# A change to a kernel

A Trainium2 kernel in raw Bass. Each change is traced through the code before it is run; then its result is given, and at the end why.

## The inputs

The reference program's inputs, by name, type and shape:

~~~text
x: float32 [16, 100, 512]
ctx_2048: float32 [16, 361, 512]
mask_1xSxS2_ff0: float32 [1, 100, 361]
L0_attn_w_q: float32 [512, 512]
L0_attn_w_k: float32 [512, 512]
L0_attn_w_v: float32 [512, 512]
L0_attn_w_o: float32 [512, 512]
L0_xattn_Wq: float32 [512, 2048]
L0_xattn_bq: float32 [2048]
L0_xattn_Wk: float32 [512, 512]
L0_xattn_bk: float32 [512]
L0_xattn_Wv: float32 [512, 512]
L0_xattn_bv: float32 [512]
L0_xattn_Wo: float32 [2048, 512]
L0_xattn_qn_w: float32 [128]
L0_xattn_kn_w: float32 [128]
L0_ffn_router_w: float32 [512, 8]
L0_ffn_router_b: float32 [8]
L0_ffn_expert_w: float32 [8, 512, 512]
L0_ffn_expert_b: float32 [8, 512]
L0_ffn_proj_w: float32 [512, 512]
L0_ffn_proj_b: float32 [512]
L0_ffn_norm_w: float32 [512]
~~~

## The kernel

This version passes the check below. Parts that the changes do not touch are left out, as marked.

~~~python
from collections import namedtuple
from contextlib import ExitStack
import concourse.bass as bass
from concourse import mybir
F32 = mybir.dt.float32
F32R = mybir.dt.float32r
U32 = mybir.dt.uint32
BF16 = mybir.dt.bfloat16
I32 = mybir.dt.int32
ALU = mybir.AluOpType
ACT = mybir.ActivationFunctionType
AX = mybir.AxisListType
P = 128
B, S, D = 16, 100, 512
DC = D // P
# ... lines 16 to 20 left out
GB, HB = 4, 4
GT = GB * S
# ... lines 23 to 25 left out
XG = XH // XKV
# ... lines 27 to 40 left out
def wait(eng, sem, value):
    if not isinstance(value, int) or value > 0:
        eng.wait_ge(sem, value)
# ... lines 44 to 55 left out
Head = namedtuple("Head", "bank bk_s bk_in Wkh Wkl Wvh Wvl ctxr ctxh ctxl pieces w_raw w_hi w_lo ctx_in ctx_hi ctx_lo k_done")
def cross_attention_head(nc, sem, bank, bk_s, stage, Wk, Wv):
    with ExitStack() as alias:
        def sb(name, shape, dt=F32R):
            return alias.enter_context(nc.sbuf_tensor(name, shape, dt))
        Wkh, Wkl, Wvh, Wvl = [sb(f"b_{k}", [P, DC, D]) for k in ("Wkh", "Wkl", "Wvh", "Wvl")]
        ctxr = sb("b_ctxr", [P, 2, DC, KT], F32)
        ctxh, ctxl = sb("b_ctxh", [P, KC, DC, KT]), sb("b_ctxl", [P, KC, DC, KT])
    pieces = [(w[:, c:c + 2], stage[:, c // 2], h[:, c:c + 2], l[:, c:c + 2])
              for w, h, l in ((Wk, Wkh, Wkl), (Wv, Wvh, Wvl)) for c in range(0, DC, 2)]
    return Head(bank, bk_s, sem("b_bk_in"), Wkh, Wkl, Wvh, Wvl, ctxr, ctxh, ctxl, pieces, [sem("b_w_raw0"), sem("b_w_raw1")], sem("b_w_hi"), sem("b_w_lo"),
                [sem("ctx_in0"), sem("ctx_in1")], sem("ctx_hi"), sem("ctx_lo"), sem("k_done"))
def first_key_bank(bank, c):
    return bank[(0, 1, 7)[c]]
def self_attention_phase(nc, sem, head, ctxT, bk, x_nat, xT, w_q, w_k, w_v, w_o, Wq, bq, qn_w, kn_w, causal, ident, ident_s, qwork, x1_d, q_d, rs_d):
    with ExitStack() as ctx:
        def sb(name, shape, dt=F32):
            return ctx.enter_context(nc.sbuf_tensor(name, shape, dt))
        wq_s = sb("a_wq", [P, DC, D])
        wk_s = sb("a_wk", [P, DC, D])
        wvh, wvl = sb("a_wvh", [P, DC, D], F32R), sb("a_wvl", [P, DC, D], F32R)
        x1Th, x1Tl = [sb("a_x1Th0", [P, DC, GT], F32R), None], [sb("a_x1Tl0", [P, DC, GT], F32R), None]
        xs = sb("a_xs", [S, D])
        v_s = sb("a_v", [S, D])
        with nc.sbuf_tensor("a_stage", [P, 2, DC, D], F32) as stage:
            pass
        x1Th[1], x1Tl[1] = sb("a_x1Th1", [P, DC, GT], F32R), sb("a_x1Tl1", [P, DC, GT], F32R)
        qb = sb("a_qb", [P, 2, GB, XG, S])
        causal_s = sb("a_causal", [S, S])
        half_s = sb("a_half", [P, 1])
        rms_eps_s = sb("a_rms_eps", [P, 1])
        ln_eps_s = sb("a_ln_eps", [P, 1])
        carry = sb("a_carry", [S, SR + 1])
        qkw_s = sb("a_qkw", [P, 4])
        bq_s = sb("a_bq", [P, XH])
        woh, wol = sb("a_woh", [P, DC, D], F32R), sb("a_wol", [P, DC, D], F32R)
        Wqh, Wql = sb("a_Wqh", [P, 4, DC, D], F32R), sb("a_Wql", [P, 4, DC, D], F32R)
        pcarry = sb("a_pcarry", [P, 1])
        with nc.sbuf_tensor("b_head_raw", [P, 2, 2, D], F32) as head_raw:
            pass
        xTr = sb("a_xTr", [P, DC, 2 * S])
        xTh, xTl = sb("a_xTh", [P, DC, 2 * S], F32R), sb("a_xTl", [P, DC, 2 * S], F32R)
        qTs, kTs, kTn = [sb(f"a_{k}", [P, DC, 2 * S]) for k in ("qTs", "kTs", "kTn")]
        probs = sb("a_probs", [S, SR, DC, S])
        nmax = sb("a_nmax", [S, SH])
        psums = sb("a_psums", [S, SR, DC])
        rinv = sb("a_rinv", [S, SR, DC])
        pT = sb("a_pT", [S, SR, DC, S])
        oTh, oTl = sb("a_oTh", [P, DC, S], F32R), sb("a_oTl", [P, DC, S], F32R)
        x1_s = sb("a_x1", [S, D])
        stat = sb("a_stat", [S, 6])
        mv = sb("a_mv", [S, 2])
        rstd = sb("a_rstd", [S, 1])
        qrs = sb("a_qrs", [P, GT])
        qsq, ones_s = qwork
        bank = head.bank
        s_bank = bank[0:SR]
        consts, w_raw, w_hi, w_lo = sem("a_consts"), [sem("a_w_raw0"), sem("a_w_raw1")], sem("a_w_hi"), sem("a_w_lo")
        wq_in, wk_in = [[sem(f"a_{w}_in{m}") for m in range(DC)] for w in ("wq", "wk")]
        causal_in, bq_in = sem("causal_in"), sem("bq_in")
        half_set, qkw_set, ones_set = sem("a_half_set"), sem("a_qkw_set"), sem("a_ones_set")
        xT_in, x_in, xT_hi, xT_lo = sem("xT_in"), sem("x_in"), sem("xT_hi"), sem("xT_lo")
        qs_done, ks_done, qs_ev = sem("qs_done"), sem("ks_done"), sem("qs_ev")
        kn_ev, ks_ev = sem("kn_ev"), sem("ks_ev")
        sc_done, t_rdy, p_rdy = sem("sc_done"), sem("t_rdy"), sem("p_rdy")
        pt_done, pt_ev, v_done, v_ev = sem("pt_done"), sem("pt_ev"), sem("v_done"), sem("v_ev")
        rinv_set, pn_rdy = sem("rinv_set"), sem("pn_rdy")
        oT_done, oT_hi, oT_lo, y_done = sem("oT_done"), sem("oT_hi"), sem("oT_lo"), sem("y_done")
        ysum, stat_set, mv_set, rstd_set, x1_rdy = sem("ysum"), sem("stat_set"), sem("mv_set"), sem("rstd_set"), sem("x1_rdy")
        x1T_done, x1T_hi, x1T_lo = sem("x1T_done"), sem("x1T_hi"), sem("x1T_lo")
        qx_done, q_ev, sq_set = sem("qx_done"), sem("q_ev"), sem("sq_set")
        ss_done, ln_set, qrs_set = sem("ss_done"), sem("ln_set"), sem("qrs_set")
        x1_out, q_out, rs_out = sem("x1_out"), [sem("q_out0"), sem("q_out1")], sem("rs_out")
        pieces = [(w_v, wvh[:], wvl[:]), (w_o, woh[:], wol[:])]
        pieces += [(Wq[n], Wqh[:, n], Wql[:, n]) for n in range(4)]
        NPAIR = B // 2
        NQ = B // GB * XH
        TAIL = HB * (B - GB) - 1
        def heads(i):
            return [m if m >= 0 else None for m in range(HB * (i - GB) - 1, HB * (i - GB) + HB - 1)]
# ... lines 136 to 144 stand in the diff
            def store_four(u):
                group, kv = u // XKV, u % XKV
                sp.wait_ge(q_ev, XG * u + XG)
                for b in range(GB):
                    sp.dma_start(q_d[(GB * group + b) * XKV + kv], qb[:, u % 2, b].rearrange("p h t -> p (h t)")).then_inc(q_out[u % 2], 16)
                sp.wait_ge(qrs_set, u + 1)
                for r in range(XG):
                    dst = rs_d[GB * group:GB * (group + 1), kv, r, :].unsqueeze(0)
                    sp.dma_start(dst, qrs[r * SHD:r * SHD + 1, :].rearrange("p (b t) -> p b t", b=GB)).then_inc(rs_out, 16)
            def store_heads(ms):
                for m in ms:
                    if m is not None and m % XG == XG - 1:
                        store_four(m // XG)
            sp.dma_start(xTr[:], xT[0]).then_inc(xT_in, 16)
            sp.dma_start(causal_s[:], causal).then_inc(causal_in, 16)
            for dst, src, loaded in ((wk_s, w_k, wk_in), (wq_s, w_q, wq_in)):
                for m in range(DC):
                    sp.dma_start(dst[:, :, m * P:(m + 1) * P], src[:, :, m * P:(m + 1) * P]).then_inc(loaded[m], 16)
            sp.dma_start(qkw_s[:, 0:1], qn_w).then_inc(consts, 16)
            sp.dma_start(qkw_s[:, 1:2], kn_w).then_inc(consts, 16)
            sp.dma_start(ident_s[:], ident).then_inc(consts, 16)
            sp.dma_start(stage[:, 0], pieces[0][0]).then_inc(w_raw[0], 16)
            sp.dma_start(xs[:], x_nat[0]).then_inc(x_in, 16)
            sp.dma_start(stage[:, 1], pieces[1][0]).then_inc(w_raw[1], 16)
            sp.dma_start(bq_s[:], bq).then_inc(bq_in, 16)
            for i in range(B):
                if i % 2 == 0 and i // 2 + 1 < NPAIR:
                    sp.wait_ge(xT_lo, i // 2 + 1)
                    if i == 0:
                        sp.wait_ge(qs_done, 2)
                    sp.dma_start(xTr[:], xT[i // 2 + 1]).then_inc(xT_in, 16)
                if i >= 1:
                    sp.wait_ge(x1_rdy, i)
                    sp.dma_start(x1_d[i - 1], x1_s[:]).then_inc(x1_out, 16)
                    sp.wait_ge(ysum, i)
                    sp.dma_start(xs[:], x_nat[i]).then_inc(x_in, 16)
                if i == 0:
                    for n in range(2, len(pieces)):
                        sp.wait_ge(w_lo, n - 1)
                        sp.dma_start(stage[:, n % 2], pieces[n][0]).then_inc(w_raw[n % 2], 16)
                store_heads(heads(i))
            sp.dma_start(head.bk_s[:], bk.partition_broadcast(KT)).then_inc(head.bk_in, 16)
            sp.wait_ge(v_done, B)
            for n in range(2):
                sp.dma_start(head_raw[:, n], head.pieces[n][0]).then_inc(head.w_raw[n], 16)
            sp.wait_ge(x1_rdy, B)
            sp.dma_start(x1_d[B - 1], x1_s[:]).then_inc(x1_out, 16)
            sp.wait_ge(oT_done, B)
            sp.wait_ge(qx_done, XH * (B // GB - 1))
            for n in range(2):
                sp.dma_start(head.ctxr[:, n], ctxT[n]).then_inc(head.ctx_in[n], 16)
            for m in range(TAIL, NQ):
                if m % XG == XG - 1:
                    store_four(m // XG)
                for n in range(2):
                    if m == KV_FRAME[n] + 3:
                        sp.wait_ge(head.w_lo, n + 1)
                        sp.dma_start(head_raw[:, n], head.pieces[2 + n][0]).then_inc(head.w_raw[n], 16)
                if m == CTX_FRAME[0] + 3:
                    sp.wait_ge(head.ctx_lo, 1)
                    sp.dma_start(head.ctxr[:, 0], ctxT[2]).then_inc(head.ctx_in[0], 16)
            sp.wait_ge(x1_out, 16 * B)
            sp.wait_ge(rs_out, 16 * NQ)
            for slot in q_out:
                sp.wait_ge(slot, 16 * GB * NQ // XG // 2)
        @block.tensor
        def _(pe):
            def project(pair, w, ms, loaded):
# ... lines 213 to 218 stand in the diff
                        mm = pe.matmul(p_bank(pair, is_q, m // 2)[:, m % 2 * 2 * S:(m % 2 + 1) * 2 * S],
                                       lhsT=w[:, c, m * P:(m + 1) * P], rhs=xTr[:, c, :], start=c == 0, stop=c == DC - 1)
                    if m % 2:
                        mm.then_inc(qs_done if is_q else ks_done, 1)
            def query_head(m):
                group, kv, cols = m // XH, m // XG % XKV, slice(m % XG * XHD, (m % XG + 1) * XHD)
                if m % XH == 0:
                    pe.wait_ge(x1T_lo, GB * (group + 1))
                if group == 0 and m % XG == 0:
# ... lines 228 to 244 stand in the diff
                                   start=True, stop=True)
                mm.then_inc(ss_done, 1)
            def transpose_x1(b):
                pe.wait_ge(x1_rdy, b + 1)
                for c in range(DC):
                    mm = pe.transpose(bank[6][:, c * S:(c + 1) * S], x1_s[:, c * P:(c + 1) * P], ident_s[0:S, 0:S])
                mm.then_inc(x1T_done, 1)
            def context_keys(c):
                pe.wait_ge(head.ctx_lo, c + 1)
                pe.wait_ge(head.w_lo, 2)
                product3(pe, first_key_bank(bank, c)[0:KT, :], lambda i: head.ctxh[:, c, i, :], lambda i: head.ctxl[:, c, i, :],
                         lambda i: head.Wkh[:, i, :], lambda i: head.Wkl[:, i, :], range(DC)).then_inc(head.k_done, 1)
            project(0, wk_s, range(DC), wk_in)
            project(0, wq_s, range(DC), wq_in)
            pe.wait_ge(consts, 48)
            for i in range(B):
                pair, par = i // 2, i % 2
                m = heads(i)
                pe.wait_ge(qs_ev, 2 * (pair + 1))
                pe.wait_ge(ks_ev, pair + 1)
                if par == 1 and pair + 1 < NPAIR:
                    pe.wait_ge(kn_ev, 2 * (pair + 2))
                cols = slice(par * S, (par + 1) * S)
                for c in range(DC):
                    for r in range(SR):
                        mm = pe.matmul(s_bank[r][0:S, c * S:(c + 1) * S], lhsT=qTs[r * SHD:(r + 1) * SHD, c, cols],
                                       rhs=kTs[r * SHD:(r + 1) * SHD, c, cols], start=True, stop=True)
                        if c == DC - 1:
                            mm.then_inc(sc_done, 1)
                if m[0] is not None:
                    query_head(m[0])
                pe.wait_ge(xT_lo, pair + 1)
                if i == 0:
                    keep_busy(pe, bank[6][:, 0:P], ident_s, 8)
                    pe.wait_ge(w_lo, 1)
                else:
                    pe.wait_ge(oT_lo, i)
                product3(pe, bank[7][0:S, :], lambda c: xTh[:, c, cols], lambda c: xTl[:, c, cols],
                         lambda c: wvh[:, c, :], lambda c: wvl[:, c, :], range(2), last=False)
                if i > GB:
                    transpose_x1(i - 1)
                product3(pe, bank[7][0:S, :], lambda c: xTh[:, c, cols], lambda c: xTl[:, c, cols],
# ... lines 287 to 295 stand in the diff
                        keep_busy(pe, bank[6][:, 0:P], ident_s, 4 if r else 8)
                    pe.wait_ge(pn_rdy, 4 * i + r + 1)
                    for c in range(DC):
# ... lines 299 to 304 stand in the diff
                for c in range(DC):
                    for r in range(SR):
                        h = SR * c + r
# ... lines 308 to 327 stand in the diff
            query_head(t)
            keep_busy(pe, bank[3][:, 0:P], ident_s, 8)
            transpose_x1(B - 1)
            keep_busy(pe, bank[3][:, 0:P], ident_s, 8)
            for m in range(t + 1, NQ):
                query_head(m)
                if m % XG == 0:
                    square_sums(m // XG - 1)
            context_keys(0)
            square_sums(NQ // XG - 1)
            context_keys(1)
            context_keys(2)
        @block.scalar
        def _(act):
            def split_hi(n):
                act.wait_ge(w_raw[n % 2], 16 * (n // 2 + 1))
                act.activation(pieces[n][1], stage[:, n % 2], ACT.Copy).then_inc(w_hi, 1)
            def context_weights_hi(n):
                act.wait_ge(head.w_raw[n % 2], 16 * (n // 2 + 1))
                act.activation(head.pieces[n][2], head_raw[:, n % 2], ACT.Copy).then_inc(head.w_hi, 1)
            def scaled_q(pair, half):
                act.wait_ge(qs_done, 2 * pair + half + 1)
                act.activation(qTs[:, 2 * half:2 * half + 2].rearrange("p c t -> p (c t)"), p_bank(pair, True, half)[:, 0:4 * S], ACT.Copy,
                               scale=float(SHD) ** -0.5).then_inc(qs_ev, 1)
            def split_xT(pair):
                act.wait_ge(xT_in, 16 * (pair + 1))
                act.activation(xTh[:], xTr[:], ACT.Copy).then_inc(xT_hi, 1)
            def exponent(i, r):
                act.wait_ge(t_rdy, 4 * i + r + 1)
                for c in range(DC):
                    h = r * DC + c
                    e = act.activation(probs[:, r, c, :], probs[:, r, c, :], ACT.Exp, scale=-1.0,
                                       bias=nmax[:, h:h + 1], accum_out=psums[:, r, c:c + 1])
                e.then_inc(p_rdy, 1)
            def probs_T(i, r):
                act.wait_ge(pt_done, 4 * i + r + 1)
                act.activation(pT[:, r].rearrange("k c t -> k (c t)"), s_bank[r][0:S, 0:DC * S], ACT.Copy).then_inc(pt_ev, 1)
            def rows_hi(b):
                par = b // GB % 2
                act.wait_ge(x1T_done, b + 1)
                if b == GB:
                    act.wait_ge(w_lo, len(pieces))
                if b % GB == 0 and b >= 2 * GB:
                    act.wait_ge(qx_done, XH * (b // GB - 1))
                act.activation(x1Th[par][:, :, b % GB * S:(b % GB + 1) * S],
                               bank[6][:, 0:DC * S].rearrange("p (c t) -> p c t", c=DC), ACT.Copy).then_inc(x1T_hi, 1)
            def head_squares(m):
                if m is None:
                    return
                act.wait_ge(q_ev, m + 1)
                if m >= SQ:
                    act.wait_ge(ss_done, (m - SQ) // XG + 1)
                act.activation(qsq[:, m % SQ], q_bank(m)[:, 0:GT], ACT.Square, bias=bq_s[:, m % XH:m % XH + 1]).then_inc(sq_set, 1)
            def roots(u):
                act.wait_ge(ss_done, u + 1)
                wait(act, rs_out, 16 * XG * u)
                act.activation(qrs[:], ss_bank(u)[:, 0:GT], ACT.Ln, bias=rms_eps_s[:, 0:1]).then_inc(ln_set, 1)
                act.wait_ge(ln_set, u + 1)
                act.activation(qrs[:], qrs[:], ACT.Exp, scale=-0.5).then_inc(qrs_set, 1)
            act.preload_act_table_set("natural_log_exp_and_others")
            split_xT(0)
            scaled_q(0, 0)
            scaled_q(0, 1)
            split_hi(0)
            split_hi(1)
            act.wait_ge(half_set, 3)
            act.wait_ge(bq_in, 16)
            for i in range(B):
                pair, par = i // 2, i % 2
                m = heads(i)
                exponent(i, 0)
                exponent(i, 1)
                if i >= 1:
                    rows_hi(i - 1)
                head_squares(m[0])
                exponent(i, 2)
                exponent(i, 3)
                if i == 1:
# ... lines 406 to 416 stand in the diff
                act.activation(oTh[:].rearrange("p c t -> p (c t)"), bank[7][:, 0:DC * S], ACT.Copy).then_inc(oT_hi, 1)
# ... lines 418 to 426 stand in the diff
                    split_hi(4)
                head_squares(m[3])
            t = TAIL
            head_squares(t)
            rows_hi(B - 1)
            for m in range(t + 1, NQ):
                head_squares(m)
                if m % XG == 0:
                    roots(m // XG - 1)
                if m in KV_FRAME:
                    context_weights_hi(KV_FRAME.index(m))
            roots(NQ // XG - 1)
        @block.vector
        def _(dve):
            def split_lo(n):
                dve.wait_ge(w_hi, n + 1)
                dve.tensor_tensor(pieces[n][2], stage[:, n % 2], pieces[n][1].bitcast(F32),
                                  ALU.subtract).then_inc(w_lo, 1)
            def context_weights_lo(n):
                dve.wait_ge(head.w_hi, n + 1)
                dve.tensor_tensor(head.pieces[n][3], head_raw[:, n % 2], head.pieces[n][2].bitcast(F32),
                                  ALU.subtract).then_inc(head.w_lo, 1)
            def copy_k(pair, half):
                dve.wait_ge(ks_done, 2 * pair + half + 1)
                dve.tensor_copy(kTn[:, 2 * half:2 * half + 2].rearrange("p c t -> p (c t)"),
                                p_bank(pair, False, half)[:, 0:4 * S]).then_inc(kn_ev, 1)
            def split_xT(pair):
                dve.wait_ge(xT_hi, pair + 1)
                dve.tensor_tensor(xTl[:], xTr[:], xTh[:].bitcast(F32), ALU.subtract).then_inc(xT_lo, 1)
            def masked(i, r):
                dve.wait_ge(sc_done, 4 * i + r + 1)
                dve.memset(carry[:, r:r + 1], 0.0)
                for c in range(DC):
                    h = r * DC + c
                    t = dve.tensor_tensor_reduce(out=probs[:, r, c, :], in0=s_bank[r][0:S, c * S:(c + 1) * S],
                                                 in1=causal_s[:], scale=-1.0, scalar=BIG, op0=ALU.add,
                                                 op1=ALU.min, accum_out=nmax[:, h:h + 1])
                t.then_inc(t_rdy, 1)
            def invert_sums(i, r):
                dve.wait_ge(p_rdy, 4 * i + r + 1)
                dve.reciprocal(rinv[:, r], psums[:, r]).then_inc(rinv_set, 1)
            def residual(b):
                wait(dve, x1_out, 16 * b)
                dve.wait_ge(x_in, 16 * (b + 1))
                dve.wait_ge(y_done, b + 1)
                dve.tensor_tensor(x1_s[:], bank[6][0:S, :], xs[:], ALU.add).then_inc(ysum, 1)
            def statistics(b):
                dve.wait_ge(ysum, b + 1)
                dve.bn_stats(stat[:], x1_s[:]).then_inc(stat_set, 1)
                dve.wait_ge(stat_set, b + 1)
                dve.memset(carry[:, SR:SR + 1], 0.0)
                dve.bn_aggr(mv[:], stat[:]).then_inc(mv_set, 1)
            def apply_norm(b):
                dve.wait_ge(rstd_set, 2 * (b + 1))
                dve.tensor_scalar(x1_s[:], x1_s[:], mv[:, 0:1], rstd[:, 0:1], ALU.subtract, ALU.mult).then_inc(x1_rdy, 1)
            def rows_lo(b):
                par, cols = b // GB % 2, slice(b % GB * S, (b % GB + 1) * S)
                dve.wait_ge(x1T_hi, b + 1)
                dve.tensor_tensor(x1Tl[par][:, :, cols], bank[6][:, 0:DC * S].rearrange("p (c t) -> p c t", c=DC),
                                  x1Th[par][:, :, cols].bitcast(F32), ALU.subtract).then_inc(x1T_lo, 1)
            def queries(m):
                if m is None:
                    return
                u = m // XG
                dve.wait_ge(qx_done, m + 1)
                if m == 0:
                    dve.wait_ge(w_lo, len(pieces))
                if m % XG == 0:
                    wait(dve, q_out[u % 2], 16 * GB * (u // 2))
                dve.tensor_scalar(qb[:, u % 2, :, m % XG, :], q_bank(m)[:, 0:GT].rearrange("p (b t) -> p b t", b=GB),
                                  bq_s[:, m % XH:m % XH + 1], qkw_s[:, 3:4], ALU.add, ALU.mult).then_inc(q_ev, 1)
            dve.memset(half_s[:], -0.5).then_inc(half_set, 1)
            dve.memset(rms_eps_s[:], XHD * RMS_EPS).then_inc(half_set, 1)
            dve.memset(ln_eps_s[:], LN_EPS).then_inc(half_set, 1)
            split_xT(0)
            copy_k(0, 0)
            copy_k(0, 1)
            dve.wait_ge(causal_in, 16)
            dve.wait_ge(consts, 48)
            dve.tensor_tensor(qkw_s[:, 2:3], qkw_s[:, 0:1], qkw_s[:, 1:2], ALU.mult).then_inc(qkw_set, 1)
            dve.wait_ge(qkw_set, 1)
            dve.tensor_scalar(qkw_s[:, 3:4], qkw_s[:, 2:3], float(XHD) ** 0.5, None, ALU.mult).then_inc(qkw_set, 1)
            dve.memset(ones_s[:], 1.0).then_inc(ones_set, 1)
            split_lo(0)
            split_lo(1)
            dve.wait_ge(bq_in, 16)
            dve.wait_ge(qkw_set, 2)
            for i in range(B):
                pair, par = i // 2, i % 2
                m = heads(i)
                if i >= 1:
                    residual(i - 1)
                masked(i, 0)
                if i >= 1:
                    statistics(i - 1)
                masked(i, 1)
                if i >= 1:
                    apply_norm(i - 1)
                masked(i, 2)
                invert_sums(i, 0)
                masked(i, 3)
                queries(m[0])
                invert_sums(i, 1)
                if i >= 1:
                    rows_lo(i - 1)
                if i == 1:
# ... lines 533 to 538 stand in the diff
                    split_lo(5)
                queries(m[1])
                queries(m[2])
                dve.wait_ge(oT_hi, i + 1)
                dve.tensor_tensor(oTl[:].rearrange("p c t -> p (c t)"), bank[7][:, 0:DC * S],
# ... lines 544 to 552 stand in the diff
                    split_lo(3)
                queries(m[3])
            t = TAIL
            residual(B - 1)
            statistics(B - 1)
            apply_norm(B - 1)
            queries(t)
            rows_lo(B - 1)
            for m in range(t + 1, NQ):
                queries(m)
                if m in KV_FRAME:
                    context_weights_lo(KV_FRAME.index(m))
        @block.gpsimd
        def _(pool):
            def keys_in_place(pair):
                pool.wait_ge(kn_ev, 2 * (pair + 1))
                pool.tensor_tensor(pcarry[:], half_s[:, 0:1], half_s[:, 0:1], ALU.add)
                pool.tensor_scalar(kTs[:].rearrange("p c t -> p (c t)"), kTn[:].rearrange("p c t -> p (c t)"), 1.0, 1.0,
                                   ALU.mult, ALU.mult).then_inc(ks_ev, 1)
            def split_context(c):
                pool.wait_ge(head.ctx_in[c % 2], 16 * (c // 2 + 1))
                pool.tensor_scalar(head.ctxh[:, c], head.ctxr[:, c % 2], 1.0, 1.0, ALU.mult, ALU.mult).then_inc(head.ctx_hi, 1)
                pool.wait_ge(head.ctx_hi, c + 1)
                pool.tensor_tensor(head.ctxl[:, c], head.ctxr[:, c % 2], head.ctxh[:, c].bitcast(F32),
                                   ALU.subtract).then_inc(head.ctx_lo, 1)
            def normalise(i, r):
                pool.wait_ge(rinv_set, 4 * i + r + 1)
                pool.tensor_tensor(probs[:, r], probs[:, r], rinv[:, r].unsqueeze(2).to_broadcast([S, DC, S]),
                                   ALU.mult).then_inc(pn_rdy, 1)
            def row_root(b):
                pool.wait_ge(mv_set, b + 1)
                pool.tensor_tensor(rstd[:], mv[:, 1:2], ln_eps_s[0:S, :], ALU.add).then_inc(rstd_set, 1)
                pool.wait_ge(rstd_set, 2 * b + 1)
                pool.tensor_tensor(rstd[:], rstd[:], half_s[0:S, 0:1], ALU.pow).then_inc(rstd_set, 1)
            pool.wait_ge(half_set, 3)
            keys_in_place(0)
            for i in range(B):
                pair, par = i // 2, i % 2
                if i >= 1:
                    row_root(i - 1)
                normalise(i, 0)
                normalise(i, 1)
                normalise(i, 2)
                normalise(i, 3)
                if par == 1 and pair + 1 < NPAIR:
                    pool.wait_ge(sc_done, 4 * i + 4)
                    keys_in_place(pair + 1)
            t = TAIL
            row_root(B - 1)
            for m in range(t + 1, NQ):
                if m - 1 in CTX_FRAME:
                    split_context(CTX_FRAME.index(m - 1))
def cross_attention_phase(nc, sem, head, stage, ctxT, Wo, bv, mask, ident_s, router_w, router_b, route_c, expert_w, Ehl, x1_d, q_d, rs_d, x2_d):
    with ExitStack() as ctx:
        def sb(name, shape, dt=F32):
            return ctx.enter_context(nc.sbuf_tensor(name, shape, dt))
        first_pieces = expert_alias(nc, expert_w, Ehl, PRE, "b")
        Wkh, Wkl, Wvh, Wvl, ctxr, ctxh, ctxl = head.Wkh, head.Wkl, head.Wvh, head.Wvl, head.ctxr, head.ctxh, head.ctxl
        sb("b_head_w", [P, 4, DC, D])
        sb("b_head_r", [P, 2, DC, KT])
        for k in range(2):
            sb(f"b_head_c{k}", [P, KC, DC, KT])
        junk = sb("b_junk", [KT, XKV * XHD])
        kn = sb("b_kn", [KT, 2, XKV * XHD])
        mask_s = sb("b_mask", [S, SE])
        bk_s = head.bk_s
        bv_s = sb("b_bv", [P, XKV])
        half_s = sb("b_half", [P, XG])
        rms_eps_s = sb("b_rms_eps", [P, XG])
        ln_eps_s = sb("b_ln_eps", [P, 1])
        carry = sb("b_carry", [S, XG + 1])
        pcarry = sb("b_pcarry", [P, 16])
        Woh, Wol = sb("b_Woh", [P, XH, D], F32R), sb("b_Wol", [P, XH, D], F32R)
        with nc.sbuf_tensor("b_q_raw", [P, 2, 2, XG * S], F32) as q_raw:
            pass
        q_s = sb("b_q", [P, 2, 2, XG * S], F32R)
        kss, krs = sb("b_kss", [KT, KC, XKV]), sb("b_krs", [KT, KC, XKV])
        with nc.sbuf_tensor("b_equal", [S, (B - 1) * E * E], F32) as equal_s:
            pass
        kTh = sb("b_kTh", [P, 2, XKV, SEP + 1], F32R)
# ... lines 633 to 642 left out
        bank = head.bank
        s_bank, t_bank, o_bank, kv_bank, y_bank = bank[0:2], bank[2:4], bank[4], bank[5:7], bank[7]
# ... lines 645 to 682 left out
        def key_bank(jn, c):
            return first_key_bank(bank, c) if isinstance(jn, int) and jn == 0 else kv_bank[KEY_BANK[c]]
# ... lines 685 to 690 left out
        def _(sp):
            def load_ctx(jn, c):
                if c == 0:
                    wait(sp, ctx_lo, 3 * jn)
# ... lines 695 to 698 left out
            def load_q(n, slot, free):
                wait(sp, s_done, free)
# ... lines 701 to 709 left out
            def body(j, par):
                first, last, past = kinds(j)
                if not past:
# ... lines 713 to 734 left out
                    wait(sp, ysum, j)
# ... lines 736 to 750 left out
        def _(pe):
            def scores(j, s, h, par):
# ... lines 753 to 756 left out
                wait(pe, t_rdy, 16 * j + 4 * s + h - 1)
                q = [q_s[:, s % 2, k, h * S:(h + 1) * S] for k in range(2)]
                k_ = [kTh[:, par, s, 0:SEQ], kTl[:, par, s, 0:SEQ]]
                product3(pe, s_bank[h % 2][0:S, 0:SEQ], lambda c: q[0], lambda c: q[1],
                         lambda c: k_[0], lambda c: k_[1], range(1)).then_inc(s_done, 1)
            def transpose_probs(n, s, c):
                if c == 0:
                    pe.wait_ge(p_rdy, 4 * n + 4)
                    wait(pe, pt_lo, 3 * n)
# ... lines 766 to 771 left out
            def values_product(n, kv, j):
# ... lines 773 to 775 left out
                wait(pe, o_lo, n)
# ... lines 777 to 784 left out
            def keys(jn, c, chunks=range(DC)):
                if chunks[0] == 0:
                    pe.wait_ge(ctx_lo, 3 * jn + c + 1)
                    if c < 2:
                        wait(pe, v_lo, 3 * (jn - 1) + c + 2)
                    elif not (isinstance(jn, int) and jn == 0):
# ... lines 791 to 806 left out
            def output(j, kv, heads=range(XG)):
                if heads[0] == 0:
                    pe.wait_ge(o_lo, 4 * j + kv + 1)
                if kv == 0 and heads[0] == 0:
                    wait(pe, ysum, j)
# ... lines 812 to 837 left out
            def body(j, par):
                first, last, past = kinds(j)
                for s in range(1 if past else 4):
                    n, before = 4 * j + s, not (first and s == 0)
# ... lines 842 to 849 left out
                    for h in range(3):
                        if now:
                            scores(j, s, h, par)
                        if first and s == 1 and h == 0:
                            keep_busy(pe, kv_bank[0][:, 0:P], ident_s, 16)
                        if before:
# ... lines 856 to 861 left out
                    if now:
                        scores(j, s, 3, par)
# ... lines 864 to 881 left out
                    if before and not (first and s == 2):
# ... lines 883 to 896 left out
                elif first:
# ... lines 898 to 900 left out
        def _(act):
# ... lines 902 to 904 left out
            def keys_hi(jn, c, par):
                act.wait_ge(kt_done, 3 * jn + c + 1)
                act.activation(kTh[:, par, :, c * KT:(c + 1) * KT],
# ... lines 908 to 924 left out
            def x2_transposed(b):
                act.wait_ge(rt_done, b + 1)
                wait(act, lg_done, b)
# ... lines 928 to 941 left out
            def body(j, par):
                first, last, past = kinds(j)
                for s in range(1 if past else 4):
                    n, before, now = 4 * j + s, not (first and s == 0), not past
                    for h in range(3):
                        if before:
# ... lines 948 to 958 left out
                    if before:
# ... lines 960 to 969 left out
                    if s in (2, 3) and not last:
                        keys_hi(j + 1, s - 2, 1 - par)
                    if s == 3 and not last:
                        keys_hi(j + 1, 2, 1 - par)
# ... lines 974 to 977 left out
        def _(dve):
# ... lines 979 to 982 left out
            def key_squares(jn, c):
# ... lines 984 to 987 left out
                wait(dve, k_ss, 3 * jn + c)
# ... lines 989 to 1000 left out
            def keys_lo(jn, c, par):
                dve.wait_ge(kt_hi, 3 * jn + c + 1)
                cols = slice(c * KT, (c + 1) * KT)
                dve.tensor_tensor(kTl[:, par, :, cols],
                                  kv_bank[KEY_T_BANK[c]][:, 0:XKV * KT].rearrange("d (k t) -> d k t", k=XKV),
                                  kTh[:, par, :, cols].bitcast(F32), ALU.subtract).then_inc(kt_lo, 1)
# ... lines 1007 to 1046 left out
            def body(j, par):
                first, last, past = kinds(j)
                for s in range(1 if past else 4):
                    n, before, now = 4 * j + s, not (first and s == 0), not past
                    for h in range(3):
# ... lines 1052 to 1055 left out
                        if s == 3 and h == 0 and not last:
                            keys_lo(j + 1, 0, 1 - par)
                        if before:
# ... lines 1059 to 1081 left out
                    if before:
# ... lines 1083 to 1090 left out
                    if s == 3 and not last:
                        keys_lo(j + 1, 1, 1 - par)
                        keys_lo(j + 1, 2, 1 - par)
# ... lines 1094 to 1114 left out
            def add_up(tmp, b0, b1, before):
                n = b1 - b0
                equal, above = [a.rearrange("p (b e f) -> p b e f", e=E, f=E) for a in tmp]
                dve.wait_ge(rk, before + 1)
                dve.tensor_tensor(equal, equal, tri_s.rearrange("p (a b) -> p a b", a=E).unsqueeze(1).to_broadcast([S, n, E, E]),
                                  ALU.mult).then_inc(rk, 1)
                dve.wait_ge(rk, before + 3)
                dve.tensor_tensor(above, above, equal, ALU.add).then_inc(rk, 1)
                dve.wait_ge(rk, before + 4)
# ... lines 1124 to 1146 left out
        def _(pool):
            def carry_wait(k):
                pool.tensor_tensor(pcarry[:, k:k + 1], half_s[:, 0:1], half_s[:, 0:1], ALU.add)
            def split_ctx(jn, c):
                pool.wait_ge(ctx_in[c % 2], ctx_loads(jn, c))
                wait(pool, v_done, 3 * (jn - 1) + c + 1)
# ... lines 1153 to 1181 left out
            def body(j, par):
# ... lines 1183 to 1216 left out
def expert_alias(nc, expert_w, split, count, phase):
    pieces = []
    with ExitStack() as raw:
        low = []
        for e in range(count):
            raw.enter_context(nc.sbuf_tensor(f"{phase}_Eskip{e}", [P, DC, D], F32))
            low.append(raw.enter_context(nc.sbuf_tensor(f"{phase}_Eraw{e}", [P, DC, D], F32)))
    return [split_piece(expert_w[e], low[e], split[:, e], k) for e in range(count) for k in range(2)]
def split_piece(src, raw, hl, k):
    half = slice(2 * k, 2 * k + 2)
    return [src[:, half]] + [a[:, half].rearrange("p c d -> p (c d)") for a in (raw, hl[:, 0], hl[:, 1])]
# ... lines 1228 to 1235 left out
def feed_forward_phase(nc, sem, bank, stage, rank_set, x2_out, x2_d, y_d, pick_d, expert_w, Ehl, expert_b, proj_w, proj_b, norm_w,
# ... lines 1237 to 1239 left out
    with ExitStack() as ctx:
        def sb(name, shape, dt=F32):
            return ctx.enter_context(nc.sbuf_tensor(name, shape, dt))
        with ExitStack() as tail:
            def tl(name, shape, dt=F32):
                return tail.enter_context(nc.sbuf_tensor(name, shape, dt))
# ... lines 1246 to 1264 left out
        with ExitStack() as early:
            def rt(name, shape):
                return early.enter_context(nc.sbuf_tensor(name, shape, F32))
# ... lines 1268 to 1289 left out
        t_bank, h_bank, p_bank = bank[0:2], bank[2:4], bank[2:4]
        in_bank, all_bank, tok_bank = bank[5:8]
# ... lines 1292 to 1356 left out
        def _(pe):
# ... lines 1358 to 1378 left out
            for j in range(NJ):
# ... lines 1380 to 1383 left out
                wait(pe, h_rdy, j - 1)
# ... lines 1385 to 1406 left out
            for t in range(NT):
# ... lines 1408 to 1412 left out
                wait(pe, u_rdy, t - 1)
# ... lines 1414 to 1422 left out
        def _(act):
# ... lines 1424 to 1431 left out
            def slots_hi(j):
                act.wait_ge(gt_done, j + 1)
                wait(act, h_done, j - 1)
                act.activation(xgh[:, j % 2].rearrange("p c t -> p (c t)"), t_bank[j % 2][:], ACT.Copy).then_inc(g_hi, 1)
            slots_hi(0)
            for j in range(NJ):
# ... lines 1438 to 1442 left out
                wait(act, y_out[j % 2], 16 * (j // 2))
# ... lines 1444 to 1454 left out
            def combined_hi(t):
                n = rows(t)
                act.wait_ge(ct_done, t + 1)
                wait(act, p_done, t - 1)
# ... lines 1459 to 1488 left out
        def _(dve):
# ... lines 1490 to 1588 left out
            for j in range(NJ):
# ... lines 1590 to 1597 left out
                wait(dve, y_rdy, j - 1)
# ... lines 1599 to 1663 left out
        def _(pool):
# ... lines 1665 to 1667 left out
            def gather_slots(j):
                wait(pool, gt_done, j - 2 * NG + 1)
# ... lines 1670 to 1716 left out
def build(nc, args, out):
# ... lines 1718 to 1724 left out
    def early_sem(name):
        first.append(nc.alloc_semaphore(name=name))
        return first[-1]
    with ExitStack() as ctx:
        def sem(name):
            return ctx.enter_context(nc.semaphore(name))
# ... lines 1731 to 1738 left out
        bank = [ctx.enter_context(nc.psum_tensor(f"bank{k}", [P, 512], F32)) for k in range(8)]
        head = cross_attention_head(nc, sem, bank, bk_s, stage, a["Wk"], a["Wv"])
# ... lines 1741 to 1748 left out
        feed_forward_phase(nc, sem, bank, stage, rank_set, x2_out, x2_d, y_d, pick_d, a["expert_w"], Ehl, a["expert_b"], a["proj_w"],
# ... lines 1750 to 1807 left out
~~~

## The check

Each version is built for the chip and then run in the instruction-level simulator with its race detector on. The run must end, and the outputs must be finite and agree with the reference within bounds. A version can fail by a data race, a semaphore race, a deadlock, NaN or inf, wrong values, a read of memory that it has not written, or a refusal by the build. The simulator fills memory that was never written with NaN and refuses most reads of bytes that still belong to an earlier tile.

## Change 1, to the kernel above

~~~diff
--- before.py
+++ after.py
@@ -136,9 +136,9 @@
         def q_bank(m):
             return bank[4 + m % 2]
         def ss_bank(u):
-            return bank[4] if XG * u + XG < TAIL else bank[2 + u % 2]
+            return bank[6] if XG * u + XG < TAIL else bank[2 + u % 2]
         def p_bank(pair, is_q, half):
-            return bank[4 + half] if 1 <= pair <= GB // 2 else bank[half if is_q else 2 + half]
+            return bank[4 + half] if pair else bank[half if is_q else 2 + half]
         block = ctx.enter_context(nc.Block())
         @block.sync
         def _(sp):
@@ -213,6 +213,8 @@
                 is_q = w is wq_s
                 pe.wait_ge(xT_in, 16 * (pair + 1))
                 for m in ms:
+                    if pair and m % 2 == 0:
+                        wait(pe, sq_set, HB * (2 * pair - 2 + is_q - GB) - 1 + m // 2)
                     if pair == 0:
                         pe.wait_ge(loaded[m], 16)
                     for c in range(DC):
@@ -228,17 +230,13 @@
                     pe.wait_ge(w_lo, 3 + kv)
                 if m >= 2:
                     pe.wait_ge(sq_set, m - 1)
-                if m % XG == 2 and XG <= m < TAIL:
-                    pe.wait_ge(ln_set, m // XG)
                 product3(pe, q_bank(m)[:, 0:GT], lambda c: Wqh[:, kv, c, cols], lambda c: Wql[:, kv, c, cols],
                          lambda c: x1Th[group % 2][:, c, :], lambda c: x1Tl[group % 2][:, c, :], range(DC)).then_inc(qx_done, 1)
             def square_sums(u):
                 if u == 0:
                     pe.wait_ge(ones_set, 1)
-                if ss_bank(u) is bank[4]:
-                    pe.wait_ge(sq_set, XG * u + XG + 1)
-                else:
-                    pe.wait_ge(sq_set, XG * u + XG)
+                pe.wait_ge(sq_set, XG * u + XG)
+                if ss_bank(u) is not bank[6]:
                     pe.wait_ge(ln_set, u - 1)
                 for r in range(XG):
                     mm = pe.matmul(ss_bank(u)[r * SHD:(r + 1) * SHD, 0:GT], lhsT=ones_s[:], rhs=qsq[:, (XG * u + r) % SQ],
@@ -287,9 +285,9 @@
                          lambda c: wvh[:, c, :], lambda c: wvl[:, c, :], range(2, DC), first=False).then_inc(v_done, 1)
                 if 1 <= i <= GB:
                     transpose_x1(i - 1)
-                if i < GB:
+                if pair + 1 < NPAIR:
                     project(pair + 1, (wk_s, wq_s)[par], range(DC), (wk_in, wq_in)[par])
-                if m[1] is not None:
+                elif m[1] is not None:
                     query_head(m[1])
                 for r in range(SR):
                     if i == 0:
@@ -299,6 +297,10 @@
                         mm = pe.transpose(s_bank[r][0:S, c * S:(c + 1) * S], probs[:, r, c, :], ident_s[0:S, 0:S])
                     mm.then_inc(pt_done, 1)
                 if m[2] is not None:
+                    if pair + 1 < NPAIR:
+                        pe.wait_ge((kn_ev, qs_ev)[par], 2 * (pair + 1) + 1)
+                        query_head(m[1])
+                        pe.wait_ge((kn_ev, qs_ev)[par], 2 * (pair + 1) + 2)
                     query_head(m[2])
                 pe.wait_ge(v_ev, i + 1)
                 pe.wait_ge(pt_ev, 4 * i + SR)
@@ -308,20 +310,17 @@
                         mm = pe.matmul(bank[7][r * SHD:(r + 1) * SHD, c * S:(c + 1) * S],
                                        lhsT=v_s[:, h * SHD:(h + 1) * SHD], rhs=pT[:, r, c, :], start=True, stop=True)
                 mm.then_inc(oT_done, 1)
+                if i >= 1:
+                    pe.wait_ge(x1T_lo, i)
                 if m[0] is not None:
                     square_sums(m[0] // XG)
-                if i >= GB and pair + 1 < NPAIR:
-                    if par == 0:
-                        project(pair + 1, wk_s, range(DC), wk_in)
-                    else:
-                        project(pair + 1, wq_s, range(DC), wq_in)
                 if m[3] is not None:
                     query_head(m[3])
+                if m[0] is not None:
+                    pe.wait_ge(ln_set, m[0] // XG + 1)
                 pe.wait_ge(oT_lo, i + 1)
                 if i == 0:
                     pe.wait_ge(w_lo, 2)
-                elif i >= 1:
-                    pe.wait_ge(x1T_lo, i)
                 product3(pe, bank[6][0:S, :], lambda c: oTh[:, c, :], lambda c: oTl[:, c, :],
                          lambda c: woh[:, c, :], lambda c: wol[:, c, :], range(DC)).then_inc(y_done, 1)
             t = TAIL
@@ -406,11 +405,17 @@
                     split_hi(5)
                 act.wait_ge(v_done, i + 1)
                 act.activation(v_s[:], bank[7][0:S, :], ACT.Copy).then_inc(v_ev, 1)
+                if i >= GB and par == 1 and pair + 1 < NPAIR:
+                    scaled_q(pair + 1, 0)
+                    scaled_q(pair + 1, 1)
                 probs_T(i, 0)
                 probs_T(i, 1)
-                head_squares(m[1])
+                if pair + 1 == NPAIR:
+                    head_squares(m[1])
                 probs_T(i, 2)
                 probs_T(i, 3)
+                if pair + 1 < NPAIR:
+                    head_squares(m[1])
                 if i == 0:
                     split_hi(2)
                 act.wait_ge(oT_done, i + 1)
@@ -418,9 +423,10 @@
                 head_squares(m[2])
                 if m[0] is not None:
                     roots(m[0] // XG)
-                if par == 1 and pair + 1 < NPAIR:
+                if i < GB and par == 1:
                     scaled_q(pair + 1, 0)
                     scaled_q(pair + 1, 1)
+                if par == 1 and pair + 1 < NPAIR:
                     split_xT(pair + 1)
                 if i == 0:
                     split_hi(3)
@@ -533,6 +539,10 @@
                     split_lo(4)
                 invert_sums(i, 2)
                 invert_sums(i, 3)
+                if i >= GB and par == 0 and pair + 1 < NPAIR:
+                    dve.wait_ge(ks_ev, pair + 1)
+                    copy_k(pair + 1, 0)
+                    copy_k(pair + 1, 1)
                 if i == 0:
                     split_lo(2)
                 if i == 1:
@@ -544,9 +554,10 @@
                                   oTh[:].bitcast(F32).rearrange("p c t -> p (c t)"), ALU.subtract).then_inc(oT_lo, 1)
                 if pair + 1 < NPAIR:
                     if par == 0:
-                        dve.wait_ge(ks_ev, pair + 1)
-                        copy_k(pair + 1, 0)
-                        copy_k(pair + 1, 1)
+                        if i < GB:
+                            dve.wait_ge(ks_ev, pair + 1)
+                            copy_k(pair + 1, 0)
+                            copy_k(pair + 1, 1)
                     else:
                         split_xT(pair + 1)
                 if i == 0:
~~~

### Trace

1. Hunks in order.
- `ss_bank`: non-tail sums move from bank 4 to bank 6. `p_bank`: every pair from 1 on uses banks 4 and 5.
- `project`: a `sq_set` wait before m = 0 and m = 2 when `pair` is nonzero.
- `query_head`: its `ln_set` wait goes. `square_sums`: `sq_set` to 4u+4, and `ln_set` only outside bank 6.
- PE loop: `project` always before the probs transposes while `pair + 1 < NPAIR`; `query_head(m[1])` moves behind them, with `kn_ev`/`qs_ev` waits; `x1T_lo` moves up; a new `ln_set` wait stands before the y product.
- ACT: `scaled_q` earlier for odd i >= 4; `head_squares(m[1])` after `probs_T(i, 3)`.
- DVE: `copy_k` earlier for even i >= 4.

2. Constants. TAIL = 4*12-1 = 47. `heads(4)` = [None,0,1,2], `heads(5)` = [3,4,5,6], `heads(15)` = [43..46]. `bank[(0, 1, 7)[c]]` and the frames are not touched. NPAIR = 8, so projection runs for i = 0..13. Where `m[0]` exists it is the last of its four (3, 7, ..., 43), so u runs 0..10 in the loop, and 4u+4 <= 44 < 47 puts all of these sums in bank 6. SQ's value is on a line left out; the old bank 4 sum already waited for the square of `m[1]` before summing, so SQ allowed that later ordering.

3. Does `project` overwrite a head still being read in bank 4 or 5? The argument pair is i//2+1, and `2 * pair - 2 + is_q` equals i. The wait is therefore 4(i-4)-1+m//2. At i = 5: m = 0 waits 3 (heads 0, 1, 2 squared, bank 4's last being 2), and m = 2 waits 4 (head 3, bank 5). At i = 13: 35 and 36, covering head 34 in bank 4 and head 35 in bank 5. A square follows `q_ev`, so the DVE read is finished too. At i = 4 the values are -1 and 0, which `wait` skips; no head has been issued then.

4. Do earlier projections leave banks 4 and 5 free? For i < 4, an odd iteration starts with `pe.wait_ge(kn_ev, 2 * (pair + 2))` and an even one with `qs_ev` 2(pair+1), so both halves are evacuated before the next project. For i >= 4 heads intervene. `kn_ev` value 2(pair+1)+1 is exactly `copy_k(pair+1, 0)`: at i = 4 it is 7, then 8. The q side at i = 5 uses `qs_ev` 7, 8. Head `m[1]` is even, bank 4, behind half 0; head `m[2]` is odd, bank 5, behind half 1. This ordering holds.

5. Do the remaining head banks stay ordered? `m[3]` in bank 4 waits `sq_set` m[3]-1, which covers `m[1]`. The next `m[0]` in bank 5 waits for `m[2]`. At i = 14 (heads 39..42), `query_head(40)` in bank 4 waits 39, which covers head 38. Closed.

6. Bank 6 now carries x1 transposes, sums and y. `square_sums` follows `pe.wait_ge(x1T_lo, i)`; `rows_lo(i-1)` increments it after `x1T_hi`, so both ACT's and DVE's reads of the transposes are complete. The transpose itself follows `x1_rdy` i, hence follows the residual's read of the previous y. ACT's Ln reads the sums and increments `ln_set`; PE waits `ln_set` u+1 before y overwrites them. At i = 5, u = 0, the wait is 1; at i = 15, u = 10, it is 11. The Trainium skill's PSUM page says two engines on one bank and quadrant collide, but here every handover has a semaphore.

7. Does removing the `ln_set` wait in `query_head` leave something open? It protected sums in bank 4 before `m[3]`. No sums lie in bank 4 now. The tail sum u = 11 uses bank 3 and keeps `ln_set` 10. Its inputs wait on `sq_set` 48. The sums in bank 6 need only 4u+4 squares, which name precisely the `qsq` slots read.

8. Can the new waits form a cycle? Take i = 5. PE issues head 3, the v product and then project; its m = 2 wait needs square 3. ACT reaches that after two exponents and `rows_hi(4)`, whose transpose PE has already issued (i > GB). DVE's `queries(3)` follows masking and `invert_sums(5, 0)`, none needing project. ACT then copies v, and `scaled_q` waits `qs_done`, which project supplies. PE's transposes need `pn_rdy`, supplied through DVE's `invert_sums`, all independent of the heads. PE then waits `qs_ev` 7 and 8, already on ACT's path ahead of `probs_T`. No cycle.

9. The same at i = 4, even. DVE's `copy_k` follows `invert_sums(4, 3)`, so normalising is not blocked. It waits `ks_ev` 3, from the earlier `keys_in_place(2)`. Head 0 needs `x1T_lo` 4; `rows_lo(3)` precedes `copy_k` in DVE's order, and its transpose precedes project on PE.

10. The y end of an iteration: PE issues sums and `m[3]`, then waits `ln_set`. ACT reaches `roots` after oT, `head_squares(m[1])` and `head_squares(m[2])`; both heads were issued before oT. `roots` also waits `rs_out` 64u, from `store_four(u-1)` in SP's previous trip, which needs only that trip's `qrs_set`. `m[3]` needs the square of `m[1]`, earlier on ACT. This ends.

11. Are source buffers overwritten early? `scaled_q` writes `qTs` while iteration i's scores may read it: `qs_done` comes from matmuls issued after the scores, and the TensorE page of the Trainium skill says matmuls complete in program order; ACT has also passed `t_rdy` 4i+4. `kTn` is guarded by `ks_ev`. `xTr` is reloaded after `xT_lo`, which follows ACT's `split_xT`, still after both `scaled_q` halves in either branch. SP's load for pair+1 needs `xT_lo` from the previous odd trip only, so the earlier project gets its data. `xTh` rewriting follows `v_done`.

12. Does the exit from the loop leave something unguarded? At i = 13 project(7) is the last; i = 14 and 15 take the `elif`, with ACT's `head_squares(m[1])` back between `probs_T(i, 1)` and `probs_T(i, 2)`. Head 47 in bank 5 waits `sq_set` 46, head 45. The aliased `head_raw` loads, and the `Wkh` writes that ACT makes from them, still follow `v_done` 16, after all projections on PE. Shapes are unchanged and no memory is added; in each bank the two groups of a projection, even m and then odd m, run one after another, so no `first_mm` clears an unfinished sum.

13. Forecast: no suspicion remains open. The riskiest new access is the sums in bank 6 between the x1 transposes and y; `pe.wait_ge(x1T_lo, i)` closes it in front and `pe.wait_ge(ln_set, m[0] // XG + 1)` behind. The residual doubt is SQ on an unseen line.

Verdict before the run: it passes the check (chance of passing: 86 in 100).

### Result

The version passed the check. It also gave the right result on a Trainium2 chip.

## Why change 1 passed

A near version deadlocked:

~~~text
DeadlockException: Deadlock detected!
simulate(): machine quiescent with 61 timeline(s) still parked — deadlock:
  core 0 I-101: parked on SemWait { wait: SyncWait { sync_type: semaphore, id: 154, ant_name: Some("x1_rdy"), wait_mode: sem_ge_imm, wait_value: Some(5), wait_reg: None }, receive_overhead_ns: 0 }
  core 0 I-3300: parked on SemWait { wait: SyncWait { sync_type: semaphore, id: 140, ant_name: Some("pt_done"), wait_mode: sem_ge_imm, wait_value: Some(17), wait_reg: None }, receive_overhead_ns: 8 }
[cut]
~~~

From that version to this one:

~~~diff
--- before.py
+++ after.py
@@ -214,7 +214,6 @@
                 pe.wait_ge(xT_in, 16 * (pair + 1))
                 for m in ms:
-                    before = HB * (2 * pair - is_q - 1 - GB) + m // 2
-                    if pair and before - 1 >= 0 and m % 2 == 0:
-                        pe.wait_ge(sq_set, before)
+                    if pair and m % 2 == 0:
+                        wait(pe, sq_set, HB * (2 * pair - 2 + is_q - GB) - 1 + m // 2)
                     if pair == 0:
                         pe.wait_ge(loaded[m], 16)
~~~

The weakest place is the added wait in `project`. From pair 1 on, `p_bank` puts projections in banks 4 and 5, which the query heads also use, so the `sq_set` value must be high enough to cover the heads already there and low enough to be reachable.

The passing value `HB * (2 * pair - 2 + is_q - GB) - 1 + m // 2` equals 4(i-4)-1+m//2. At i = 4 that is -1 and 0, skipped by `wait`, as no head has been issued. At i = 5 it is 3 and 4: heads 0 to 2, then head 3.

The near version used `HB * (2 * pair - is_q - 1 - GB) + m // 2`. At i = 4 (pair 3, `wk_s`) that is 4, then 5. Heads 0 to 2 come only later in PE's order, so `sq_set` stays 0 and PE stops before the probs transposes. The message fits: `pt_done` has 16 from i = 0 to 3, so ACT's `probs_T(4, 0)` parks at 17. Likely SP parks on `x1_rdy` 5, since `apply_norm(4)` needs the y of i = 4. PE's own entry is not among the lines printed.

At i = 5 the near formula gives 0 (skipped) and 1 where 3 and 4 are needed; not run, as the deadlock came first. The deciding rule, that an in-order queue must not wait on an increment depending on its own later instruction, comes from code and message.

The trace in hindsight. The forecast was right. Step 3 decided it: values -1 and 0 at i = 4, 3 and 4 at i = 5, 35 and 36 at i = 13 all recount. Steps 4 and 6 close the evacuation and bank 6.

Step 10 is false in "needs only that trip's `qrs_set`": `store_four` first has `sp.wait_ge(q_ev, XG * u + XG)`.

Step 11 is false in "from the previous odd trip only": at i = 0 the value 1 comes from the opening `split_xT(0)`, and `sp.wait_ge(qs_done, 2)` is added. Step 8 is too broad in "all independent of the heads": DVE's `invert_sums(5, 1)` stands behind `queries(3)`, which waits for head 3; PE has issued that head before project, so no cycle follows.

None of these changes the finding.

Steps 2 and 13 rested on SQ, which is left out; the pass settles that doubt in the simulator, and the chip gave the right result.

To carry over. When a projection moves into banks shared with later work and gains a counted wait, evaluate the count at the first trip where that work starts, for both operand cases, against what the same queue has already issued.
